# A change to a kernel

A Trainium2 kernel in raw Bass for eight cores. Each change is traced through the code before it is run; then its result is given, and at the end why.

## The inputs

From the reference program:

~~~python
kernel_name = 'mk_recurrent_d1_jaxref_2048_fd1d37'
def setup_inputs(seed: int = 0):
    np.random.seed(seed)
    _w = jnp.asarray
    def _L0_attn_setup():
        import jax, jax.numpy as jnp
        import numpy as np
        N_EMBD = 2048
        N_Q_HEAD = 16
        N_KV_HEADS = 4
        HEAD_SIZE = N_EMBD // N_Q_HEAD
        GROUP = N_Q_HEAD // N_KV_HEADS
        ROPE_BASE = 10000.0
        def apply_rope(x, seq_offset=0):
            B, H, T, D = x.shape
            half = D // 2
            inv_freq = 1.0 / ROPE_BASE ** (jnp.arange(0, half, dtype=jnp.float32) / half)
            pos = jnp.arange(seq_offset, seq_offset + T, dtype=jnp.float32)
            ang = pos[:, None] * inv_freq[None, :]
            cos = jnp.cos(ang)[None, None].astype(x.dtype)
            sin = jnp.sin(ang)[None, None].astype(x.dtype)
            x1, x2 = (x[..., :half], x[..., half:])
            return jnp.concatenate([x1 * cos - x2 * sin, x2 * cos + x1 * sin], axis=-1)
        key = jax.random.key(seed)
        k0, k1, k2, k3, k4 = jax.random.split(key, 5)
        B, T = (4, 2048)
        s = 1.0 / np.sqrt(N_EMBD)
        x = jax.random.normal(k0, (B, T, N_EMBD), dtype=jnp.float32)
        Wq = jax.random.normal(k1, (N_Q_HEAD * HEAD_SIZE, N_EMBD), dtype=jnp.float32) * s
        Wk = jax.random.normal(k2, (N_KV_HEADS * HEAD_SIZE, N_EMBD), dtype=jnp.float32) * s
        Wv = jax.random.normal(k3, (N_KV_HEADS * HEAD_SIZE, N_EMBD), dtype=jnp.float32) * s
        Wp = jax.random.normal(k4, (N_EMBD, N_Q_HEAD * HEAD_SIZE), dtype=jnp.float32) * s
        return {'x': x, 'Wq': Wq, 'Wk': Wk, 'Wv': Wv, 'Wp': Wp}
    _L0_attn_in = _L0_attn_setup()
    def _L0_ffn_setup():
        import jax, jax.numpy as jnp
        import numpy as np
        ZERO_POINT = 128.0
        def _dequant(wq, scale):
            return (wq.astype(jnp.float32) - ZERO_POINT) * scale[:, None]
        key = jax.random.key(seed)
        ks = jax.random.split(key, 7)
        H, I = (2048, 8192)
        B, S = (2, 2048)
        hidden_state = jax.random.normal(ks[0], (B, S, H), dtype=jnp.float32)
        gate_w = jax.random.randint(ks[1], (I, H), 0, 256, dtype=jnp.int32)
        up_w = jax.random.randint(ks[2], (I, H), 0, 256, dtype=jnp.int32)
        down_w = jax.random.randint(ks[3], (H, I), 0, 256, dtype=jnp.int32)
        gate_scale = jax.random.uniform(ks[4], (I,), dtype=jnp.float32) * 0.02
        up_scale = jax.random.uniform(ks[5], (I,), dtype=jnp.float32) * 0.02
        down_scale = jax.random.uniform(ks[6], (H,), dtype=jnp.float32) * 0.02
        return {'hidden_state': hidden_state, 'gate_w': gate_w, 'gate_scale': gate_scale, 'up_w': up_w, 'up_scale': up_scale, 'down_w': down_w, 'down_scale': down_scale}
    _L0_ffn_in = _L0_ffn_setup()
    _d = {
        "L0_attn_x": _L0_attn_in["x"],
        "L0_attn_Wq": _L0_attn_in["Wq"],
        "L0_attn_Wk": _L0_attn_in["Wk"],
        "L0_attn_Wv": _L0_attn_in["Wv"],
        "L0_attn_Wp": _L0_attn_in["Wp"],
        "L0_ffn_gate_w": _L0_ffn_in["gate_w"],
        "L0_ffn_gate_scale": _L0_ffn_in["gate_scale"],
        "L0_ffn_up_w": _L0_ffn_in["up_w"],
        "L0_ffn_up_scale": _L0_ffn_in["up_scale"],
        "L0_ffn_down_w": _L0_ffn_in["down_w"],
        "L0_ffn_down_scale": _L0_ffn_in["down_scale"],
    }
    _x0 = _d["L0_attn_x"]
    _d["L0_attn_x"] = jax.random.normal(jax.random.fold_in(jax.random.key(seed), 1), (8, 2048, 2048), dtype=_x0.dtype)
    del _x0
    return _d
~~~

## The kernel

This version passes the check below. Parts that the changes do not touch are left out, as marked.

~~~python
import numpy as np
from contextlib import ExitStack
import concourse.bass as bass
import concourse.mybir as mybir
from concourse.bass_utils import run_bass_kernel_spmd
from concourse.alu_op_type import AluOpType as OP
F32 = mybir.dt.float32
BF16 = mybir.dt.bfloat16
I32 = mybir.dt.int32
AF = mybir.ActivationFunctionType
AX = mybir.AxisListType.X
T = 2048
CD = 2048
FI = 8192
NT = 16
NCC = 16
NIC = 64
NU = 256
NP = NU // 2
SC = float(1.0 / np.sqrt(128.0))
KB = 1024
SEM_NAMES = (
    ["cst", "msk", "tab", "a_st", "a_mv", "a_sd", "a_rc", "a_mb", "a_xn", "a_tp", "a_ev",
     "kv_mm", "rp", "v_ev", "q_mm", "wv_ld", "prep", "t_sum", "kt_ld", "v_ld",
# ... lines 25 to 31 stand in the diff
    + [f"wq_ld{r}" for r in range(2)] + [f"w_ld{r}" for r in range(2)]
    + [f"qp_ld{r}" for r in range(2)] + [f"y_st{r}" for r in range(2)]
# ... lines 34 to 41 stand in the diff
    return g, tt, h4, 128 * (tt + 1)
def chunks(u):
    s = unit(u)[3]
# ... lines 45 to 50 left out
NS = 128
F16 = mybir.dt.float16
YORD = [0, 1, 2, 3]
CJOBS = ([(cb, jc) for cb in range(4) for jc in YORD[0:2]]
         + [(cb, jc) for jc in YORD[2:4] for cb in range(4)]
         + [(cb, jc) for cq in range(1, 4) for jc in YORD for cb in range(4 * cq, 4 * cq + 4)])
CBANK = [5, 7, 6, 0, 1, 2, 3, 4]
def y_last(jc):
    return max(p for p in range(NP) if unit(2 * p)[1] // 4 == jc)
def step(n):
    return n // 4, n // 2, n % 2, n % 4 >= 2
def early(n):
    return [] if n in (32, 64, 96) else [2 * n]
def late(n):
# ... lines 65 to 70 stand in the diff
    S = {n: es.enter_context(nc.semaphore(n)) for n in SEM_NAMES}
    def din(name, shape, dt):
        return nc.dram_tensor(name, shape, dt, kind="ExternalInput").ap()
    x_d = din("x", [T, CD], F32)
    xT_d = din("xT", [CD, T], F32)
# ... lines 76 to 81 left out
    dw_d = din("dw", [32, 128, 4096], I32)
# ... lines 83 to 85 left out
    cos_d = din("cost", [128, T], F32)
    sin_d = din("sint", [128, T], F32)
    idn_d = din("idn", [128, 128], BF16)
# ... lines 89 to 100 stand in the diff
    idh = small("idh_s", 128, F16)
    msk = small("msk_s", 128, BF16)
    gs_c = small("gs_c", 64)
# ... lines 104 to 109 stand in the diff
    rc = [small(f"rc{r}", 1) for r in range(4)]
    mb = [small(f"mb{r}", 1) for r in range(4)]
    nm2 = [small(f"nm2_{r}", 2) for r in range(4)]
    nm = [small(f"nm{r}", 1) for r in range(4)]
    ls2 = [small(f"ls2_{r}", 2) for r in range(4)]
    ls = [small(f"ls{r}", 1) for r in range(4)]
    rl = [small(f"rl{r}", 1) for r in range(4)]
    def at(name, kb, cols, dt):
        with ExitStack() as tmp:
            if kb:
                tmp.enter_context(nc.sbuf_tensor(f"pad_{name}", [128, int(kb * KB)],
                                                 mybir.dt.uint8))
            return tmp.enter_context(nc.sbuf_tensor(name, [128, cols], dt))
    def bank(name, b, n, dt=F32):
        with ExitStack() as tmp:
            if b:
                tmp.enter_context(nc.psum_tensor(f"pad_{name}", [128, 512 * b], F32))
            return tmp.enter_context(
                nc.psum_tensor(name, [128, (512 if dt == F32 else 1024) * n], dt))
# ... lines 129 to 151 left out
    ga = [at(f"ga{r}", 144 + 2 * r, 512, F32) for r in range(8)]
    KT = at("KT", 176, T, BF16)
    V = at("V", 180, NT * 128, BF16)
    s1 = [at(f"s1_{r}", 184 + 2 * r, 512, F32) for r in range(2)]
    s5 = at("s5", 188, 512, F32)
    rr = at("rr", 190, 512, F32)
    qq = at("qq", 192, 512, F32)
    hs = [at(f"hs{r}", (194, 195, 196, 197, 200, 202, 203, 204)[r], 512, BF16) for r in range(8)]
    qp = [at(f"qp{r}", 198 + r, 512, BF16) for r in range(2)]
    ys = [at(f"ys{r}", 201 + 0.5 * r, 256, BF16) for r in range(2)]
    wp = [at(f"wp{r}", (160, 164, 168, 172, 144, 148, 152, 156)[r], 2048, BF16)
# ... lines 163 to 174 stand in the diff
    o_ps = bank("o_ps", 4, 1)
    X_ps = bank("X_ps", 5, 1)
# ... lines 177 to 184 stand in the diff
        return YC[jc][:, hd * 512:hd * 512 + 512]
    def sync_program(e):
        for tt in range(NT):
# ... lines 188 to 193 left out
        for q in range(64):
            h, jc = q // 4, q % 4
            e.wait_ge(S["rp"], 4 * (16 + q + 1))
            e.dma_start(q_scr[h // 4, :, 4 * jc:4 * jc + 4, h % 4, :],
                        qst[jc][:].rearrange("p (a t) -> p a t", a=4)
                        ).then_inc(S[f"q_st{jc}"], 16)
# ... lines 200 to 207 left out
        for n in range(NS):
# ... lines 209 to 214 left out
            if n in (32, 64, 96):
                load_kt(e, n // 32)
# ... lines 217 to 232 stand in the diff
        store_y(e, NS - 1)
# ... lines 234 to 269 stand in the diff
            e.wait_ge(S["s_mm"], CH0[4 * (b - 1)])
        if b == 0:
# ... lines 272 to 283 left out
    def transpose_p(e, u):
        g, tt, h4, s = unit(u)
# ... lines 286 to 291 left out
                :, 0:tt + 1, (u % 2) * 128:(u % 2) * 128 + 128],
            E[u % 2][:, 0:s]).then_inc(S[f"tr{u % 4}"], 16)
# ... lines 294 to 326 stand in the diff
            e.wait_ge(S[f"xld{t}"], 16)
            e.dma_start(wk[j][:], wk_d[j]).then_inc(S[f"wk_ld{j}"], 16)
# ... lines 329 to 339 left out
        for n in range(NS):
# ... lines 341 to 353 left out
            e.tensor_tensor(qq[:], qq[:], s5[:], OP.add).then_inc(S["c22"], 1)
# ... lines 355 to 357 left out
        e.wait_ge(S["hh"], 4 * 64)
        e.wait_ge(S["c_mm"], 8)
# ... lines 360 to 379 stand in the diff
        e.dma_start(wq[h % 2][:], wq_d[h]).then_inc(S[f"wq_ld{h % 2}"], 16)
    def load_wp(e, cb):
        e.dma_start(wp[cb % 8][:], wp_d[cb]).then_inc(S[f"wp_ld{cb % 8}"], 16)
    def load_w(e, mt):
        e.dma_start(raw[mt % 2][:], (uw_d if mt % 2 else gw_d)[mt // 2]
                    ).then_inc(S[f"w_ld{mt % 2}"], 16)
    def t_sum(e, i, dst, x, y):
        if i > 1:
            e.wait_ge(S["t_sum"], i - 1)
        e.tensor_tensor(dst, x, y, OP.subtract).then_inc(S["t_sum"], 1)
# ... lines 390 to 409 left out
    def ln_tail(e, tt):
# ... lines 411 to 415 left out
        e.scalar_tensor_tensor(mb[tt % 4][:], mv[tt % 4][:, 0:1], -1.0, rc[tt % 4][:],
                               OP.mult, OP.mult).then_inc(S["a_mb"], 1)
    def rope(e, i, ps, jc, dst, scale):
        a, b = t1[i % 2], t2[i % 2]
        c0, c1 = jc * 512, jc * 512 + 512
        e.wait_ge(S[f"cos_ld{jc}"], 32)
        if i >= 2:
            e.wait_ge(S["rp"], 4 * (i - 1))
        e.scalar_tensor_tensor(a[:], ps[:], scale, cos_b[:, c0:c1], OP.mult, OP.mult
                               ).then_inc(S["rp"], 1)
        e.scalar_tensor_tensor(b[0:64, :], ps[64:128, :], scale, sin_b[64:128, c0:c1],
                               OP.mult, OP.mult).then_inc(S["rp"], 1)
        e.scalar_tensor_tensor(b[64:128, :], ps[0:64, :], scale, sin_b[0:64, c0:c1],
                               OP.mult, OP.mult).then_inc(S["rp"], 1)
        e.wait_ge(S["rp"], 4 * i + 3)
        e.tensor_tensor(dst, a[:], b[:], OP.add).then_inc(S["rp"], 1)
    def w_sub(e, mt):
        e.wait_ge(S[f"w_ld{mt % 2}"], 16 * (mt // 2 + 1))
        e.tensor_scalar(raw[mt % 2][:], raw[mt % 2][:], -128.0, None, OP.add
                        ).then_inc(S["w_sub"], 1)
    def w_sums(e, mt, first):
        w, z = raw[mt % 2], ws[mt % 2]
        a11, a12, a21, a22 = (w[:, i * 1024:i * 1024 + 1024] for i in range(4))
        z1, z2, z3, z4 = (z[:, i * 1024:i * 1024 + 1024] for i in range(4))
        e.wait_ge(S["w_sub"], mt + 1)
        if first:
            if mt >= 2:
                e.wait_ge(S["p3"], 2 * (mt - 1))
            e.tensor_tensor(z1, a21, a22, OP.add).then_inc(S["w_sum"], 1)
            e.wait_ge(S["w_sum"], 4 * mt + 1)
            e.tensor_tensor(z2, z1, a11, OP.subtract).then_inc(S["w_sum"], 1)
        else:
            e.tensor_tensor(z3, a11, a21, OP.subtract).then_inc(S["w_sum"], 1)
            e.wait_ge(S["w_sum"], 4 * mt + 2)
            e.tensor_tensor(z4, a12, z2, OP.subtract).then_inc(S["w_sum"], 1)
    def row_max(e, u):
# ... lines 452 to 459 left out
        if len(ch) == 2:
            e.wait_ge(S["mx"], CH0[u + 1])
            e.tensor_tensor(nm[u % 4][:], nm2[u % 4][:, 0:1], nm2[u % 4][:, 1:2],
                            OP.min).then_inc(S["nmin"], 1)
    def normalise(e, u):
        ch, s = chunks(u), unit(u)[3]
        e.wait_ge(S["ex"], CH0[u + 1])
        if len(ch) == 2:
            e.tensor_tensor(ls[u % 4][:], ls2[u % 4][:, 0:1], ls2[u % 4][:, 1:2],
                            OP.add).then_inc(S["lsum"], 1)
# ... lines 470 to 474 left out
        e.tensor_scalar(E[u % 2][:, 0:s], E[u % 2][:, 0:s], rl[u % 4][:], None,
                        OP.mult).then_inc(S["nrm"], 1)
    def h_part(e, n, i, src):
        k2, mt, half, up = step(n)
# ... lines 479 to 491 stand in the diff
            ln_tail(e, tt)
        for c in range(4):
# ... lines 494 to 522 left out
        for n in range(NS):
            k2, mt, half, up = step(n)
# ... lines 525 to 529 left out
            e.tensor_tensor(rr[:], Y_ps[:], s1[n % 2][:], OP.add).then_inc(S["r"], 1)
# ... lines 531 to 538 left out
            e.tensor_tensor(qq[:], Y_ps[:], s1[n % 2][:], OP.add).then_inc(S["q"], 1)
# ... lines 540 to 548 left out
            e.tensor_tensor(rr[:], Z_ps[:], rr[:], OP.add).then_inc(S["c12"], 1)
# ... lines 550 to 553 left out
            e.tensor_tensor(s1[n % 2][:], Y_ps[:], s1[n % 2][:], OP.add
                            ).then_inc(S["c21"], 1)
            if up:
                e.wait_ge(S["c12"], n + 1)
                h_part(e, n, 2, rr)
            if more:
                if half:
# ... lines 561 to 603 stand in the diff
            e.wait_ge(S["a_rc"], tt - 3)
        e.activation(sd[tt % 4][:], mv[tt % 4][:, 1:2], AF.Sqrt, bias=eps_c[:], scale=1.0
                     ).then_inc(S["a_sd"], 1)
    def ln_apply(e, tt):
# ... lines 608 to 610 left out
        e.activation(xnb[tt % 2][:], xr[tt % 4][:], AF.Identity, bias=mb[tt % 4][:],
                     scale=rc[tt % 4][:]).then_inc(S["a_xn"], 1)
    def xnT_evict(e, tt):
        e.wait_ge(S["a_tp"], tt + 1)
        e.activation(XC[tt // 4][:].rearrange("p (c t) -> p c t", c=NCC)[
                         :, :, (tt % 4) * 128:(tt % 4 + 1) * 128],
                     tp[tt % 2][:].rearrange("p (c t) -> p c t", c=NCC),
                     AF.Identity).then_inc(S["a_ev"], 1)
    def v_evict(e, tt):
# ... lines 620 to 623 left out
        e.activation(vst[i][:], jb[i][:], AF.Identity).then_inc(S["v_ev"], 1)
    def kv_store(e, c, i):
        e.wait_ge(S["rp"], 4 * (4 * c + i + 1))
# ... lines 627 to 637 left out
    def y_evict(e, p):
# ... lines 639 to 641 left out
        e.activation(ys[p % 2][:], o_ps[:, 0:256], AF.Identity).then_inc(S["y_ev"], 1)
    def exps(e, u):
# ... lines 644 to 652 left out
        for i, (a, b) in enumerate(ch):
            e.activation(E[u % 2][:, a:b], sc[(CH0[u] + i) % 2][:, 0:b - a], AF.Exp,
                         bias=nm[u % 4][:], accum_out=ls2[u % 4][:, i:i + 1]
                         ).then_inc(S["ex"], 1)
    def gate_part(e, n, i, src):
        k2, mt, half, up = step(n)
        if k2 >= 1:
            e.wait_ge(S["hh"], 4 * (2 * (k2 - 1) + half) + i + 1)
        k = 2 * k2 + h_place(i)[0]
        e.activation(ga[4 * half + i][:], src[:], AF.Silu, scale=gs_c[:, k:k + 1]
                     ).then_inc(S["ga"], 1)
    def scalar_program(e):
        e.dma_start(idh[:], idh_d).then_inc(S["cst"], 16)
        cos_load(e, 0)
        e.dma_start(gs_c[:], gs_d).then_inc(S["tab"], 16)
        e.dma_start(us_c[:], us_d).then_inc(S["tab"], 16)
# ... lines 669 to 675 stand in the diff
            if tt >= 1:
                xnT_evict(e, tt - 1)
# ... lines 678 to 680 left out
        for c in range(4):
            t0 = 4 * c + 4
            if t0 < NT:
                ln_sqrt(e, t0 + 1)
                xnT_evict(e, t0)
# ... lines 686 to 708 left out
        for n in range(NS):
            k2, mt, half, up = step(n)
# ... lines 711 to 713 left out
            e.activation(s1[n % 2][:], X_ps[:], AF.Identity).then_inc(S["s1"], 1)
# ... lines 715 to 720 left out
            e.activation(s5[:], Z_ps[:], AF.Identity).then_inc(S["s5"], 1)
# ... lines 722 to 738 left out
            if not up:
                e.wait_ge(S["c21"], n + 1)
                gate_part(e, n, 3, s1[n % 2])
        exps(e, 2 * NS - 1)
        y_evict(e, NP - 1)
        for j, (cb, jc) in enumerate(CJOBS):
# ... lines 745 to 768 stand in the diff
            e.wait_ge(S["a_ev"], tt - 1)
        for cc in range(NCC):
# ... lines 771 to 773 left out
    def rows_job(e, dst, w, jc, done):
        for cc in range(NCC):
            i = e.matmul(dst[:], w[:, cc * 128:(cc + 1) * 128], xcol(cc, jc * 512, 512),
                         start=(cc == 0), stop=(cc == NCC - 1))
        i.then_inc(done, 1)
# ... lines 779 to 786 left out
    def v_job(e, c, i):
        tt = 4 * c + i
        if tt == 0:
            e.wait_ge(S["wv_ld"], 64)
        e.wait_ge(S["rp"], 4 * tt + 3)
# ... lines 792 to 795 left out
    def product(e, ps, w, blk, x, first, done):
# ... lines 797 to 800 left out
        i.then_inc(done, 1)
    def scores(e, u):
        g, tt, h4, s = unit(u)
# ... lines 804 to 808 left out
        for i, (a, b) in enumerate(chunks(u)):
# ... lines 810 to 812 left out
            for c0 in range(a, b, 512):
                c1 = min(c0 + 512, b)
# ... lines 815 to 820 left out
    def pv(e, p):
        g, tt, h4, s = unit(2 * p)
# ... lines 823 to 834 left out
    def proj_job(e, j):
        cb, jc = CJOBS[j]
        e.wait_ge(S[f"wp_ld{cb % 8}"], 16 * (cb // 8 + 1))
        if cb == 0:
            e.wait_ge(S[f"yc_ld{jc}"], 16)
        if j >= 8:
            e.wait_ge(S["c_ev"], j - 7)
        elif j == 0:
            piece_read(e, NS - 1, 0)
        elif j == 1:
            e.wait_ge(S["c12"], NS)
        elif j == 2:
            e.wait_ge(S["c21"], NS)
        elif j <= 6:
            e.wait_ge(S["ex"], CH0[NU])
        else:
            e.wait_ge(S["y_ev"], NP)
        for hd in range(NCC):
# ... lines 853 to 866 stand in the diff
            x_transposes(e, tt)
        for c in range(4):
# ... lines 869 to 876 left out
        for q in range(64):
            h, jc = q // 4, q % 4
# ... lines 879 to 882 left out
            else:
                e.wait_ge(S["rp"], 4 * (16 + q - 4) + 3)
            rows_job(e, jb[q % 4], wq[h % 2], jc, S["q_mm"])
        e.wait_ge(S["rp"], 4 * 80)
        e.wait_ge(S["msk"], 32)
        for n in range(NS):
            k2, mt, half, up = step(n)
# ... lines 890 to 892 left out
            e.wait_ge(S["w_sub"], mt + 1)
# ... lines 894 to 896 left out
            e.wait_ge(S["w_sum"], 4 * mt + 2)
# ... lines 898 to 903 left out
            e.wait_ge(S["w_sum"], 4 * mt + 3)
# ... lines 905 to 908 left out
            e.wait_ge(S["w_sum"], 4 * mt + 4)
            e.wait_ge(S["s5"], n + 1)
            product(e, Z_ps, z, 3, x["B22"], False, S["p3"])
            e.wait_ge(S["q"], n + 1)
            product(e, Y_ps, w, 3, x["T4"], False, S["p4"])
# ... lines 914 to 916 left out
                scores(e, u)
        for j in range(64):
# ... lines 919 to 945 stand in the diff
            sync_program(e)
        @block.gpsimd
# ... lines 948 to 960 left out
def _consts():
# ... lines 962 to 968 left out
    idh = (ii == jj).astype(np.float16)
    msk = np.where(jj > ii, -1e30, 0.0).astype(ml_dtypes.bfloat16)
    return (np.ascontiguousarray(cos.astype(np.float32)),
            np.ascontiguousarray(sin.astype(np.float32)),
            np.ascontiguousarray(idn), np.ascontiguousarray(idh), np.ascontiguousarray(msk))
def _slabs(w, rows, dt):
    w = np.asarray(w, dt)
    o, i = w.shape
    w = w.reshape(o // rows, rows, i // 128, 128).transpose(0, 3, 2, 1)
    return np.ascontiguousarray(w).reshape(o // rows, 128, (i // 128) * rows)
# ... lines 979 to 987 stand in the diff
           L0_ffn_down_w, L0_ffn_down_scale):
    x = np.ascontiguousarray(np.asarray(L0_attn_x, dtype=np.float32))
    cosf, sinf, idn, idh, msk = _consts()
    common = {
        "wq": _slabs(L0_attn_Wq, 128, np.float32),
        "wk": _slabs(L0_attn_Wk, 128, np.float32),
        "wv": _slabs(L0_attn_Wv, 512, np.float32).reshape(128, 8192),
# ... lines 995 to 1001 stand in the diff
            np.asarray(L0_ffn_up_scale, np.float32).reshape(64, 128).T),
        "ds": np.ascontiguousarray(
            np.asarray(L0_ffn_down_scale, np.float32).reshape(16, 128).T),
        "cost": cosf, "sint": sinf, "idn": idn, "idh": idh, "msk": msk,
    }
    in_maps = [dict(common, x=np.ascontiguousarray(x[b]),
                    xT=np.ascontiguousarray(x[b].T)) for b in range(8)]
# ... lines 1009 to 1017 left out
~~~

## The check

Each version is built for the chip and then run in the instruction-level simulator with its race detector on. The run must end, and the outputs must be finite and agree with the reference within bounds. A version can fail by a data race, a semaphore race, a deadlock, NaN or inf, wrong values, a read of memory that it has not written, or a refusal by the build. The simulator fills memory that was never written with NaN and refuses most reads of bytes that still belong to an earlier tile.

## Change 1, to the kernel above

~~~diff
--- before.py
+++ after.py
@@ -25,7 +25,9 @@
      "p1", "p2", "p3", "p4", "p5", "p6", "p7", "w_sub", "w_sum",
      "s1", "s5", "r", "q", "c22", "c12", "c21", "ga", "hh",
      "s_mm", "pv_mm", "mx", "nmin", "ex", "lsum", "rcl", "nrm", "y_ev",
-     "c_mm", "c_ev", "d_mm", "d_grp", "d_sub", "e_g", "e_sg", "e_o"]
+     "h_t", "c_mm", "c_ev", "d_mm", "d_sub", "d_sum",
+     "d_y1", "d_xa", "d_x1", "d_z1", "d_y2", "d_x2", "d_z2", "d_y3",
+     "e_g", "e_sg", "e_o0", "e_o1"]
     + [f"xld{r}" for r in range(4)] + [f"wk_ld{r}" for r in range(4)]
     + [f"cos_ld{r}" for r in range(4)] + [f"q_st{r}" for r in range(4)]
     + [f"k_st{r}" for r in range(4)] + [f"v_st{r}" for r in range(4)]
@@ -34,8 +36,8 @@
     + [f"yc_ld{r}" for r in range(4)]
     + [f"tr{r}" for r in range(4)] + [f"h_st{r}" for r in range(8)]
     + [f"wp_ld{r}" for r in range(8)] + [f"s_st{r}" for r in range(4)]
-    + [f"hT_ld{r}" for r in range(8)] + [f"wd_ld{r}" for r in range(4)]
-    + [f"xs_ld{r}" for r in range(4)] + [f"o_st{r}" for r in range(4)]
+    + [f"tb_ld{r}" for r in range(11)] + [f"wd_ld{r}" for r in range(3)]
+    + [f"xs_ld{r}" for r in range(2)] + [f"o_st{r}" for r in range(4)]
 )
 def unit(u):
     g, tt, h4 = u // 64, (u % 64) // 4, u % 4
@@ -65,6 +67,19 @@
     return [2 * n, 2 * n + 1] if n in (32, 64, 96) else [2 * n + 1]
 def h_place(i):
     return ((0, 0), (1, 1), (0, 1), (1, 0))[i]
+ND = 64
+HBLK = {"T2": 0, "B11": 1, "T1": 2, "T3": 3, "B21": 4, "B22": 5, "T4": 6}
+HSLOT = {"B11": 0, "B22": 1, "B21": 3, "T1": 0, "T3": 2, "T2": 1, "T4": 3}
+NTB = 11
+def dstep(d):
+    return d // 32, (d // 8) % 4, d % 8
+PARTS = {d: [] for d in range(ND + 1)}
+for _i, _qs in enumerate([[0], [1], [2], [3], [4], [5], [6], [7, 8], [9, 10], [11, 12],
+                          [13, 14], [15]]):
+    PARTS[25 + _i] += [(0, _q) for _q in _qs]
+for _i, _qs in enumerate([[0, 1], [2], [3, 4], [5], [6, 7], [8], [9, 10],
+                          [11, 12, 13, 14, 15]]):
+    PARTS[57 + _i] += [(1, _q) for _q in _qs]
 def build_program():
     nc = bass.Bass("TRN2", target_bir_lowering=False)
     es = ExitStack()
@@ -89,12 +104,12 @@
     idh_d = din("idh", [128, 128], F16)
     msk_d = din("msk", [128, 128], BF16)
     out_d = nc.dram_tensor("out", [CD, T], F32, kind="ExternalOutput").ap()
-    h_scr = nc.dram_tensor("h_scr", [FI, T], BF16, kind="Internal").ap()
+    h_scr = nc.dram_tensor("h_scr", [2, 4, 7, 128, 4096], BF16, kind="Internal").ap()
     s_scr = nc.dram_tensor("s_scr", [CD, T], BF16, kind="Internal").ap()
     k_scr = nc.dram_tensor("k_scr", [4, 128, T], BF16, kind="Internal").ap()
     v_scr = nc.dram_tensor("v_scr", [4, 128, NT, 128], BF16, kind="Internal").ap()
     q_scr = nc.dram_tensor("q_scr", [4, 128, NT, 4, 128], BF16, kind="Internal").ap()
-    y_scr = nc.dram_tensor("y_scr", [4, 128, 16, 512], BF16, kind="Internal").ap()
+    y_scr = nc.dram_tensor("y_scr", [4, 16, 128, 512], BF16, kind="Internal").ap()
     def small(name, cols, dt=F32):
         return es.enter_context(nc.sbuf_tensor(name, [128, cols], dt))
     idn = small("idn_s", 128, BF16)
@@ -104,6 +119,7 @@
     us_c = small("us_c", 64)
     ds_c = small("ds_c", 16)
     eps_c = small("eps_c", 1)
+    zp_c = small("zp_c", 1)
     st = [small(f"st{r}", 24) for r in range(2)]
     mv = [small(f"mv{r}", 2) for r in range(4)]
     sd = [small(f"sd{r}", 1) for r in range(4)]
@@ -163,12 +179,14 @@
           for r in range(8)]
     sst = [at(f"sst{r}", 184 + r, 512, BF16) for r in range(4)]
     YC = [at(f"YC{c}", (64, 80, 32, 96)[YORD.index(c)], 8192, BF16) for c in range(4)]
-    hT = at("hT", 0, NIC * 1024, BF16)
-    wd = [at(f"wd{r}", (128, 140, 148, 156)[r], 4096, BF16) for r in range(4)]
-    xs = [at(f"xs{r}", 164 + 4 * r, 1024, F32) for r in range(4)]
-    sv = [at(f"sv{r}", 180 + 2 * r, 1024, BF16) for r in range(4)]
-    gg = [at(f"gg{r}", 188 + 2 * r, 512, F32) for r in range(4)]
-    oo = [at(f"oo{r}", 196 + 2 * r, 512, F32) for r in range(4)]
+    TR = [at(f"TR{r}", (0, 8, 16, 24, 48, 56, 112, 120, 196, 32, 40)[r], 4096, BF16)
+          for r in range(NTB)]
+    wd = [at(f"wd{r}", (128, 176, 160)[r], 4096, F16) for r in range(3)]
+    wz = [at(f"wz{r}", (136, 168)[r], 4096, F16) for r in range(2)]
+    acc = [at(f"acc{r}", 64 + 4 * r if r < 12 else 144 + 4 * (r - 12), 1024, F32)
+           for r in range(16)]
+    sv = [at(f"sv{r}", 184 + 2 * r, 1024, BF16) for r in range(2)]
+    xs = [at(f"xs{r}", 188 + 4 * r, 1024, F32) for r in range(2)]
     tp = [bank(f"tp{r}", 2 * r, 2, F16) for r in range(2)]
     jb = [bank(f"jb{r}", 4 + r, 1) for r in range(4)]
     sc = [bank(f"sc{r}", 2 * r, 2) for r in range(2)]
@@ -177,8 +195,9 @@
     Y_ps = bank("Y_ps", 6, 1)
     Z_ps = bank("Z_ps", 7, 1)
     c_ps = [bank(f"c_ps{r}", r, 1) for r in range(8)]
-    d_ps = [bank(f"d_ps{r}", r, 1) for r in range(8)]
-    hT3 = hT[:].rearrange("p (i t) -> p i t", i=NIC)
+    DY = [bank(f"DY{r}", (5, 0)[r], 1) for r in range(2)]
+    DX = [bank(f"DX{r}", (7, 1)[r], 1) for r in range(2)]
+    DZ = [bank(f"DZ{r}", (6, 2)[r], 1) for r in range(2)]
     def xcol(cc, t0, n):
         return XC[t0 // 512][:, cc * 512 + t0 % 512:cc * 512 + t0 % 512 + n]
     def y_col(hd, jc):
@@ -217,16 +236,19 @@
             if n >= 2:
                 store_y(e, n - 2)
             if n >= 1 and step(n - 1)[3]:
-                for i in range(4):
-                    store_h(e, n - 1, i)
+                for blk in ("B11", "B22", "B21"):
+                    store_h(e, n - 1, blk)
+            if n >= 5 and n % 4 in (1, 2):
+                for blk in ("T1", "T3", "T2", "T4"):
+                    store_h(e, n - 3, blk)
             if n in (32, 64, 96):
                 load_v(e, n // 32)
             if early(n):
                 transpose_p(e, 2 * n)
         transpose_p(e, 2 * NS - 1)
         store_y(e, NS - 2)
-        for i in range(4):
-            store_h(e, NS - 1, i)
+        for blk in ("B11", "B22", "B21"):
+            store_h(e, NS - 1, blk)
         e.wait_ge(S["p4"], NS)
         if y_last(YORD[2]) < NS - 1:
             load_yc(e, YORD[2])
@@ -234,36 +256,24 @@
         if y_last(YORD[2]) == NS - 1:
             load_yc(e, YORD[2])
         load_yc(e, YORD[3])
+        for n in (NS - 2, NS - 1):
+            for blk in ("T1", "T3", "T2", "T4"):
+                store_h(e, n, blk)
         for r in range(8):
-            e.wait_ge(S[f"h_st{r}"], 16 * 32)
+            e.wait_ge(S[f"h_st{r}"], 16 * (32 if r % 4 == 2 else 64))
         e.wait_ge(S["c_mm"], 16)
-        for ig in (0, 1, 3, 7):
-            load_hT(e, 0, ig)
-        e.wait_ge(S["c_mm"], 52)
-        load_hT(e, 0, 4)
-        e.wait_ge(S["c_mm"], 60)
-        load_hT(e, 0, 2)
-        load_hT(e, 0, 5)
+        for b in range(9):
+            load_tb(e, b)
         e.wait_ge(S["c_mm"], 64)
-        load_hT(e, 0, 6)
-        for r in range(4):
-            e.wait_ge(S[f"s_st{r}"], 16 * 16)
-        for n in range(8):
-            half, st4 = n // 4, n % 4
-            for hl in range(4):
-                hb = 4 * st4 + hl
-                if n > 0:
-                    e.wait_ge(S["e_o"], 8 * (n - 1) + 2 * hl + 2)
-                e.dma_start(xs[hl][:], xT_d[hb * 128:(hb + 1) * 128,
-                                            half * 1024:(half + 1) * 1024]
-                            ).then_inc(S[f"xs_ld{hl}"], 16)
-                e.dma_start(sv[hl][:], s_scr[hb * 128:(hb + 1) * 128,
-                                             half * 1024:(half + 1) * 1024]
-                            ).then_inc(S[f"xs_ld{hl}"], 16)
-            if n == 3:
-                for ig in range(8):
-                    piece_used(e, 24 + ig)
-                    load_hT(e, 1, ig)
+        for b in range(9, 56):
+            if b >= NTB:
+                ph, j = (b - NTB) // 7, (b - NTB) % 7
+                e.wait_ge(S["d_mm"], 7 * (8 * ph + 7) + j + 1)
+            load_tb(e, b)
+    def load_tb(e, b):
+        ph = b // 7
+        e.dma_start(TR[b % NTB][:], h_scr[ph // 4, ph % 4, b % 7]
+                    ).then_inc(S[f"tb_ld{b % NTB}"], 16)
     def load_qp(e, b):
         g, tt = b // 16, b % 16
         if b >= 2:
@@ -294,33 +304,26 @@
     def store_y(e, p):
         g, tt, h4, s = unit(2 * p)
         e.wait_ge(S["y_ev"], p + 1)
-        e.dma_start(y_scr[tt // 4, :, 4 * g + h4:4 * g + h4 + 2,
-                          (tt % 4) * 128:(tt % 4) * 128 + 128],
+        e.dma_start(y_scr[tt // 4, 4 * g + h4:4 * g + h4 + 2, :,
+                          (tt % 4) * 128:(tt % 4) * 128 + 128].rearrange("h p t -> p h t"),
                     ys[p % 2][:].rearrange("p (h t) -> p h t", h=2)
                     ).then_inc(S[f"y_st{p % 2}"], 16)
     def load_yc(e, jc):
         e.wait_ge(S["y_st0"], 16 * (y_last(jc) // 2 + 1))
         e.wait_ge(S["y_st1"], 16 * (y_last(jc) // 2 + 1))
-        e.dma_start(YC[jc][:], y_scr[jc].rearrange("p h t -> p (h t)")
+        e.dma_start(YC[jc][:].rearrange("p (h t) -> p h t", h=16),
+                    y_scr[jc].rearrange("h p t -> p h t")
                     ).then_inc(S[f"yc_ld{jc}"], 16)
-    def store_h(e, n, i):
+    def store_h(e, n, blk):
         k2, mt, half, up = step(n)
-        il, tl = h_place(i)
-        k, jc, b = 2 * k2 + il, 2 * half + tl, 2 * k2 + half
-        e.wait_ge(S["hh"], 4 * b + i + 1)
-        e.dma_start(h_scr[k * 128:(k + 1) * 128, jc * 512:(jc + 1) * 512],
+        b, i = 2 * k2 + half, HSLOT[blk]
+        if blk[0] == "B":
+            e.wait_ge(S["hh"], 4 * b + i + 1)
+        else:
+            e.wait_ge(S["h_t"], 4 * b + ("T1", "T3", "T2", "T4").index(blk) + 1)
+        kk = k2 % 8
+        e.dma_start(h_scr[half, k2 // 8, HBLK[blk], :, kk * 512:kk * 512 + 512],
                     hs[4 * half + i][:]).then_inc(S[f"h_st{4 * half + i}"], 16)
-    def piece_used(e, q):
-        n, ig = q // 8, q % 8
-        if ig < 7:
-            e.wait_ge(S["d_grp"], 7 * n + ig + 1)
-        else:
-            e.wait_ge(S["d_mm"], 8 * n + 8)
-    def load_hT(e, half, ig):
-        e.dma_start(hT3[:, 8 * ig:8 * ig + 8, :],
-                    h_scr[ig * 1024:(ig + 1) * 1024, half * 1024:(half + 1) * 1024]
-                    .rearrange("(i p) t -> p i t", p=128)
-                    ).then_inc(S[f"hT_ld{ig}"], 16)
     def gpsimd_program(e):
         for j in range(4):
             t = (1, 2, 3, 3)[j]
@@ -360,20 +363,59 @@
         for cb in range(4, 8):
             load_wp(e, cb)
         e.wait_ge(S["pv_mm"], NP)
-        e.dma_start(wd[0][:], dw_d[0]).then_inc(S["wd_ld0"], 16)
+        load_wd(e, 0)
         e.wait_ge(S["c_mm"], 16)
         for cb in range(8, 12):
             load_wp(e, cb)
+        load_wd(e, 1)
         e.wait_ge(S["c_mm"], 32)
         for cb in range(12, 16):
             load_wp(e, cb)
-        e.wait_ge(S["c_mm"], 64)
-        for q in range(1, 64):
-            if q >= 4:
-                piece_used(e, q - 4)
-            e.dma_start(wd[q % 4][:], dw_d[q % 32]).then_inc(S[f"wd_ld{q % 4}"], 16)
+        e.wait_ge(S["c_mm"], 48)
+        load_wd(e, 2)
+        for d in range(ND):
+            if 1 <= d and d + 2 < ND:
+                e.wait_ge(S["d_mm"], 7 * d)
+                load_wd(e, d + 2)
+            if d == 24:
+                load_xs(e, 0, 0)
+                load_xs(e, 0, 1)
+            for part in PARTS[d]:
+                pool_part(e, *part)
+        for part in PARTS[ND]:
+            pool_part(e, *part)
         for r in range(4):
-            e.wait_ge(S[f"o_st{r}"], 16 * 16)
+            e.wait_ge(S[f"o_st{r}"], 16 * 8)
+    def pool_part(e, half, q):
+        if on_pool(half, q):
+            add_x(e, half, q)
+        g = 16 * half + q + 2
+        if g < 32:
+            load_xs(e, g // 16, g % 16)
+    def load_wd(e, d):
+        e.dma_start(wd[d % 3][:], dw_d[d % 32]).then_inc(S[f"wd_ld{d % 3}"], 16)
+    def part_done(e, g):
+        e.wait_ge(S[f"e_o{g % 2}"], g // 2 + 1)
+    def load_xs(e, half, q):
+        g = 16 * half + q
+        if g >= 2:
+            part_done(e, g - 2)
+        else:
+            for r in range(4):
+                e.wait_ge(S[f"s_st{r}"], 16 * 16)
+        e.dma_start(xs[g % 2][:], xT_d[q * 128:(q + 1) * 128,
+                                       half * 1024:(half + 1) * 1024]
+                    ).then_inc(S[f"xs_ld{g % 2}"], 16)
+        e.dma_start(sv[g % 2][:], s_scr[q * 128:(q + 1) * 128,
+                                        half * 1024:(half + 1) * 1024]
+                    ).then_inc(S[f"xs_ld{g % 2}"], 16)
+    def on_pool(half, q):
+        return half == 1 and q % 2 == 1
+    def add_x(e, half, q):
+        g = 16 * half + q
+        e.wait_ge(S["e_sg"], g + 1)
+        e.tensor_tensor(acc[q][:], acc[q][:], xs[g % 2][:], OP.add
+                        ).then_inc(S[f"e_o{g % 2}"], 1)
     def load_wq(e, h):
         if h >= 2:
             e.wait_ge(S["q_mm"], 4 * (h - 1))
@@ -479,13 +521,29 @@
         b, k = 2 * k2 + half, 2 * k2 + h_place(i)[0]
         e.wait_ge(S["ga"], 4 * b + i + 1)
         if k2 >= 1:
-            e.wait_ge(S[f"h_st{4 * half + i}"], 16 * k2)
+            e.wait_ge(S[f"h_st{4 * half + i}"], 16 * k2 * (1 if i == 2 else 2))
         e.scalar_tensor_tensor(hs[4 * half + i][:], src[:], us_c[:, k:k + 1], ga[4 * half + i][:],
                                OP.mult, OP.mult).then_inc(S["hh"], 1)
+    def h_diffs(e, n):
+        k2, mt, half, up = step(n)
+        b = 2 * k2 + half
+        b11, b22, b12, b21 = (hs[4 * half + i] for i in range(4))
+        e.wait_ge(S["hh"], 4 * b + 4)
+        e.wait_ge(S[f"h_st{4 * half}"], 16 * (2 * k2 + 1))
+        e.tensor_tensor(b11[:], b12[:], b11[:], OP.subtract).then_inc(S["h_t"], 1)
+        e.wait_ge(S["h_t"], 4 * b + 1)
+        e.tensor_tensor(b12[:], b22[:], b12[:], OP.subtract).then_inc(S["h_t"], 1)
+        e.wait_ge(S["h_t"], 4 * b + 2)
+        e.wait_ge(S[f"h_st{4 * half + 1}"], 16 * (2 * k2 + 1))
+        e.tensor_tensor(b22[:], b22[:], b11[:], OP.subtract).then_inc(S["h_t"], 1)
+        e.wait_ge(S["h_t"], 4 * b + 3)
+        e.wait_ge(S[f"h_st{4 * half + 3}"], 16 * (2 * k2 + 1))
+        e.tensor_tensor(b21[:], b21[:], b22[:], OP.subtract).then_inc(S["h_t"], 1)
     def piece_read(e, n, i):
         k2, mt, half, up = step(n)
         e.wait_ge(S["hh" if up else "ga"], 4 * (2 * k2 + half) + i + 1)
     def vector_program(e):
+        e.memset(zp_c[:], -128.0).then_inc(S["prep"], 1)
         e.memset(eps_c[:], 1e-5).then_inc(S["prep"], 1)
         for tt in range(5):
             ln_head(e, tt)
@@ -561,43 +619,101 @@
                     w_sums(e, mt + 1, False)
                 else:
                     w_sub(e, mt + 1)
+            if n >= 4 and n % 4 < 2:
+                h_diffs(e, n - 2)
+            if n == NS - 1:
+                h_diffs(e, n - 1)
             for u in late(n):
                 row_max(e, u)
             if up:
                 e.wait_ge(S["c21"], n + 1)
                 h_part(e, n, 3, s1[n % 2])
         normalise(e, 2 * NS - 1)
+        h_diffs(e, NS - 1)
         for j, (cb, jc) in enumerate(CJOBS):
             e.wait_ge(S["c_mm"], j + 1)
             if j >= 4:
                 e.wait_ge(S[f"s_st{j % 4}"], 16 * (j // 4))
             e.tensor_copy(sst[j % 4][:], c_ps[CBANK[j % 8]][:]).then_inc(S["c_ev"], 1)
             if j == 60:
-                sub_d(e, 0)
-        sub_d(e, 1)
-        for q in range(64):
-            n, ig = q // 8, q % 8
-            if q + 2 < 64:
-                sub_d(e, q + 2)
-            if ig == 7:
-                for b in range(8):
-                    combine(e, 8 * n + b)
-    def sub_d(e, q):
-        e.wait_ge(S[f"wd_ld{q % 4}"], 16 * (q // 4 + 1))
-        e.tensor_scalar(wd[q % 4][:], wd[q % 4][:], -128.0, None, OP.add
-                        ).then_inc(S["d_sub"], 1)
-    def combine(e, i):
-        n, b = i // 8, i % 8
-        hl, jl = b // 2, b % 2
-        e.wait_ge(S["e_g"], i + 1)
-        e.wait_ge(S[f"xs_ld{hl}"], 32 * (n + 1))
-        if i >= 4:
-            e.wait_ge(S[f"o_st{i % 4}"], 16 * (i // 4))
-        e.tensor_tensor(oo[i % 4][:], gg[i % 4][:], sv[hl][:, jl * 512:jl * 512 + 512],
-                        OP.mult).then_inc(S["e_sg"], 1)
-        e.wait_ge(S["e_sg"], i + 1)
-        e.tensor_tensor(oo[i % 4][:], oo[i % 4][:], xs[hl][:, jl * 512:jl * 512 + 512],
-                        OP.add).then_inc(S["e_o"], 1)
+                d_sums(e, 0, True)
+                d_sums(e, 0, False)
+        for d in range(ND):
+            half, ph, rp = dstep(d)
+            c1, c2 = acc[2 * rp], acc[2 * rp + 1]
+            y, x, z = DY[d % 2], DX[d % 2], DZ[d % 2]
+            if ph:
+                e.wait_ge(S["d_mm"], 7 * d + 1)
+                e.wait_ge(S["d_z2"], d - 7)
+                e.tensor_tensor(c1[:, 512:1024], y[:], c1[:, 512:1024], OP.add
+                                ).then_inc(S["d_y1"], 1)
+            e.wait_ge(S["d_mm"], 7 * d + 2)
+            e.wait_ge(S["d_y1"], d + 1)
+            if ph == 0:
+                e.wait_ge(S["d_x1"], d + 1)
+            e.tensor_tensor(c1[:, 512:1024], x[:], c1[:, 512:1024], OP.add
+                            ).then_inc(S["d_xa"], 1)
+            if ph:
+                e.wait_ge(S["d_y2"], d - 7)
+                e.wait_ge(S["d_y3"], d - 7)
+                e.tensor_tensor(c2[:].rearrange("p (b t) -> p b t", b=2),
+                                x[:, None, :].to_broadcast([128, 2, 512]),
+                                c2[:].rearrange("p (b t) -> p b t", b=2), OP.add
+                                ).then_inc(S["d_x1"], 1)
+            e.wait_ge(S["d_mm"], 7 * d + 3)
+            e.wait_ge(S["d_x1"], d + 1)
+            e.tensor_tensor(c2[:, 512:1024], z[:], c2[:, 512:1024], OP.add
+                            ).then_inc(S["d_z1"], 1)
+            e.wait_ge(S["d_mm"], 7 * d + 4)
+            e.wait_ge(S["d_z1"], d + 1)
+            e.tensor_tensor(c2[:, 512:1024], y[:], c2[:, 512:1024], OP.add
+                            ).then_inc(S["d_y2"], 1)
+            if d + 1 < ND:
+                d_sums(e, d + 1, True)
+            if ph:
+                e.wait_ge(S["d_mm"], 7 * d + 5)
+                e.wait_ge(S["d_x2"], d - 7)
+                e.tensor_tensor(c1[:, 0:512], x[:], c1[:, 0:512], OP.add
+                                ).then_inc(S["d_x2"], 1)
+            if d + 1 < ND:
+                d_sums(e, d + 1, False)
+            e.wait_ge(S["d_mm"], 7 * d + 6)
+            e.wait_ge(S["d_xa"], d + 1)
+            e.tensor_tensor(c1[:, 512:1024], z[:], c1[:, 512:1024], OP.add
+                            ).then_inc(S["d_z2"], 1)
+            e.wait_ge(S["d_mm"], 7 * d + 7)
+            e.wait_ge(S["d_x1"], d + 1)
+            e.tensor_tensor(c2[:, 0:512], y[:], c2[:, 0:512], OP.add
+                            ).then_inc(S["d_y3"], 1)
+            for part in PARTS[d]:
+                combine(e, *part)
+        for part in PARTS[ND]:
+            combine(e, *part)
+    def d_sums(e, d, first):
+        w, z = wd[d % 3], wz[d % 2]
+        a11, a12, a21, a22 = (w[:, i * 1024:i * 1024 + 1024] for i in range(4))
+        z1, z2, z3, z4 = (z[:, i * 1024:i * 1024 + 1024] for i in range(4))
+        e.wait_ge(S["d_sub"], d + 1)
+        if first:
+            if d >= 2:
+                e.wait_ge(S["d_mm"], 7 * (d - 2) + 6)
+            elif d == 1:
+                e.wait_ge(S["c_mm"], 64)
+            e.tensor_tensor(z1, a21, a22, OP.add).then_inc(S["d_sum"], 1)
+            e.wait_ge(S["d_sum"], 4 * d + 1)
+            e.tensor_tensor(z2, z1, a11, OP.subtract).then_inc(S["d_sum"], 1)
+        else:
+            e.tensor_tensor(z3, a11, a21, OP.subtract).then_inc(S["d_sum"], 1)
+            e.wait_ge(S["d_sum"], 4 * d + 2)
+            e.tensor_tensor(z4, a12, z2, OP.subtract).then_inc(S["d_sum"], 1)
+    def combine(e, half, q):
+        g = 16 * half + q
+        e.wait_ge(S["e_g"], g + 1)
+        e.wait_ge(S[f"xs_ld{g % 2}"], 32 * (g // 2 + 1))
+        e.tensor_tensor(acc[q][:], acc[q][:], sv[g % 2][:], OP.mult
+                        ).then_inc(S["e_sg"], 1)
+        if not on_pool(half, q):
+            add_x(e, half, q)
     def ln_sqrt(e, tt):
         e.wait_ge(S["a_mv"], tt + 1)
         if tt >= 4:
@@ -669,7 +785,7 @@
         e.dma_start(ds_c[:], ds_d).then_inc(S["tab"], 16)
         e.dma_start(idn[:], idn_d).then_inc(S["msk"], 16)
         e.dma_start(msk[:], msk_d).then_inc(S["msk"], 16)
-        e.wait_ge(S["prep"], 1)
+        e.wait_ge(S["prep"], 2)
         for tt in range(4):
             ln_sqrt(e, tt)
             ln_apply(e, tt)
@@ -745,24 +861,55 @@
             e.wait_ge(S["c_ev"], j + 1)
             e.dma_start(s_scr[cb * 128:(cb + 1) * 128, jc * 512:(jc + 1) * 512],
                         sst[j % 4][:]).then_inc(S[f"s_st{j % 4}"], 16)
-        for i in range(64):
-            n, b = i // 8, i % 8
-            hb = 4 * (n % 4) + b // 2
-            e.wait_ge(S["d_mm"], i + 1)
-            if i >= 4:
-                e.wait_ge(S["e_sg"], i - 3)
-            e.activation(gg[i % 4][:], d_ps[b][:], AF.Silu, scale=ds_c[:, hb:hb + 1]
+            if j == 48:
+                sub_d(e, 0)
+        for d in range(ND):
+            half, ph, rp = dstep(d)
+            c1, c2 = acc[2 * rp], acc[2 * rp + 1]
+            y, x = DY[d % 2], DX[d % 2]
+            if ph == 0:
+                e.wait_ge(S["d_mm"], 7 * d + 1)
+                if half:
+                    e.wait_ge(S[f"o_st{2 * rp % 4}"], 16 * (2 * rp // 4 + 1))
+                e.activation(c1[:, 512:1024], y[:], AF.Identity).then_inc(S["d_y1"], 1)
+                e.wait_ge(S["d_mm"], 7 * d + 2)
+                if half:
+                    e.wait_ge(S[f"o_st{(2 * rp + 1) % 4}"], 16 * ((2 * rp + 1) // 4 + 1))
+                e.activation(c2[:].rearrange("p (b t) -> p b t", b=2),
+                             x[:, None, :].to_broadcast([128, 2, 512]), AF.Identity
+                             ).then_inc(S["d_x1"], 1)
+            if d >= 1 and dstep(d - 1)[1] == 3:
+                silus(e, d - 1)
+            if d + 1 < ND:
+                sub_d(e, d + 1)
+            if ph == 0:
+                e.wait_ge(S["d_mm"], 7 * d + 5)
+                e.activation(c1[:, 0:512], x[:], AF.Identity).then_inc(S["d_x2"], 1)
+            if d >= 1:
+                for part in PARTS[d - 1]:
+                    out_store(e, *part)
+        silus(e, ND - 1)
+        for part in PARTS[ND - 1] + PARTS[ND]:
+            out_store(e, *part)
+    def sub_d(e, d):
+        e.wait_ge(S[f"wd_ld{d % 3}"], 16 * (d // 3 + 1))
+        e.activation(wd[d % 3][:], wd[d % 3][:], AF.Identity, bias=zp_c[:], scale=1.0
+                     ).then_inc(S["d_sub"], 1)
+    def silus(e, d):
+        half, ph, rp = dstep(d)
+        for i, done in ((0, ("d_x2", "d_z2")), (1, ("d_y2", "d_y3"))):
+            q = 2 * rp + i
+            for sem in done:
+                e.wait_ge(S[sem], d + 1)
+            e.activation(acc[q][:], acc[q][:], AF.Silu, scale=ds_c[:, q:q + 1]
                          ).then_inc(S["e_g"], 1)
-            if i >= 2:
-                out_store(e, i - 2)
-        out_store(e, 62)
-        out_store(e, 63)
-    def out_store(e, i):
-        n, b = i // 8, i % 8
-        hb, t0 = 4 * (n % 4) + b // 2, (n // 4) * 1024 + (b % 2) * 512
-        e.wait_ge(S["e_o"], i + 1)
-        e.dma_start(out_d[hb * 128:(hb + 1) * 128, t0:t0 + 512], oo[i % 4][:]
-                    ).then_inc(S[f"o_st{i % 4}"], 16)
+    def out_store(e, half, q):
+        g = 16 * half + q
+        part_done(e, g)
+        if g >= 4:
+            e.wait_ge(S[f"o_st{g % 4}"], 16 * (g // 4))
+        e.dma_start(out_d[q * 128:(q + 1) * 128, half * 1024:(half + 1) * 1024], acc[q][:]
+                    ).then_inc(S[f"o_st{g % 4}"], 16)
     def x_transposes(e, tt):
         e.wait_ge(S["a_xn"], tt + 1)
         if tt >= 2:
@@ -853,14 +1000,20 @@
             m = e.matmul(c_ps[CBANK[j % 8]][:], wp[cb % 8][:, hd * 128:(hd + 1) * 128],
                          y_col(hd, jc), start=(hd == 0), stop=(hd == NCC - 1))
         m.then_inc(S["c_mm"], 1)
-    def down_mm(e, q, il, b):
-        n, ig = q // 8, q % 8
-        hl, jl = b // 2, b % 2
-        ic = 8 * ig + il
-        return e.matmul(d_ps[b][:], wd[q % 4][:, il * 512 + hl * 128:
-                                              il * 512 + hl * 128 + 128],
-                        hT[:, ic * 1024 + jl * 512:ic * 1024 + jl * 512 + 512],
-                        start=(ic == 0), stop=(ic == NIC - 1))
+    def down_product(e, d, ps, w, blk, h, first):
+        tb = 7 * (d // 8) + HBLK[h]
+        if d % 8 == 0:
+            e.wait_ge(S[f"tb_ld{tb % NTB}"], 16 * (tb // NTB + 1))
+        for kk in range(8):
+            i = e.matmul(ps[:], w[:, blk * 1024 + kk * 128:blk * 1024 + kk * 128 + 128],
+                         TR[tb % NTB][:, kk * 512:kk * 512 + 512],
+                         start=(first and kk == 0), stop=(kk == 7), skip_group_check=True)
+        i.then_inc(S["d_mm"], 1)
+    def bank_free(e, d, sem, b):
+        if d >= 2:
+            e.wait_ge(S[sem], d - 1)
+        else:
+            e.wait_ge(S["c_ev"], 57 + 3 * d + b)
     def tensor_program(e):
         e.wait_ge(S["cst"], 16)
         for tt in range(4):
@@ -919,27 +1072,27 @@
             if j == 3:
                 pv(e, NP - 1)
             proj_job(e, j)
-        for q in range(64):
-            n, ig = q // 8, q % 8
-            e.wait_ge(S["d_sub"], q + 1)
-            e.wait_ge(S[f"hT_ld{ig}"], 16 * (n // 4 + 1))
-            if ig in (0, 7):
-                for b in range(8):
-                    if ig == 0 and n == 0:
-                        e.wait_ge(S["c_ev"], 56 + CBANK.index(b) + 1)
-                    elif ig == 0:
-                        e.wait_ge(S["e_g"], 8 * (n - 1) + b + 1)
-                    for il in range(8):
-                        m = down_mm(e, q, il, b)
-                    if ig == 7:
-                        m.then_inc(S["d_mm"], 1)
-                if ig == 0:
-                    m.then_inc(S["d_grp"], 1)
-            else:
-                for il in range(8):
-                    for b in range(8):
-                        m = down_mm(e, q, il, b)
-                m.then_inc(S["d_grp"], 1)
+        for d in range(ND):
+            w, z = wd[d % 3], wz[d % 2]
+            y, x, zp = DY[d % 2], DX[d % 2], DZ[d % 2]
+            e.wait_ge(S["d_sum"], 4 * d + 2)
+            bank_free(e, d, "d_y3", 0)
+            down_product(e, d, y, z, 1, "T2", True)
+            bank_free(e, d, "d_x2", 1)
+            down_product(e, d, x, w, 0, "B11", True)
+            bank_free(e, d, "d_z2", 2)
+            down_product(e, d, zp, z, 0, "T1", True)
+            e.wait_ge(S["d_sum"], 4 * d + 3)
+            e.wait_ge(S["d_y1"], d + 1)
+            down_product(e, d, y, z, 2, "T3", False)
+            e.wait_ge(S["d_xa"], d + 1)
+            e.wait_ge(S["d_x1"], d + 1)
+            down_product(e, d, x, w, 1, "B21", False)
+            e.wait_ge(S["d_sum"], 4 * d + 4)
+            e.wait_ge(S["d_z1"], d + 1)
+            down_product(e, d, zp, z, 3, "B22", False)
+            e.wait_ge(S["d_y2"], d + 1)
+            down_product(e, d, y, w, 3, "T4", False)
     with nc.Block() as block:
         @block.sync
         def _(e):
@@ -979,9 +1132,9 @@
 def _pairs(w):
     w = np.asarray(w, np.int32).reshape(32, 2, 128, 2, 8, 128).transpose(0, 5, 1, 3, 4, 2)
     return np.ascontiguousarray(w).reshape(32, 128, 4096)
-def _pieces(w):
-    w = np.asarray(w, np.int32).reshape(4, 512, 8, 8, 128).transpose(0, 2, 4, 3, 1)
-    return np.ascontiguousarray(w).reshape(32, 128, 4096)
+def _down(w):
+    w = np.asarray(w, np.int32).reshape(8, 2, 128, 4, 8, 2, 128)
+    return np.ascontiguousarray(w.transpose(3, 0, 6, 1, 5, 4, 2)).reshape(32, 128, 4096)
 _NC_CACHE = [None]
 def kernel(L0_attn_x, L0_attn_Wq, L0_attn_Wk, L0_attn_Wv, L0_attn_Wp,
            L0_ffn_gate_w, L0_ffn_gate_scale, L0_ffn_up_w, L0_ffn_up_scale,
@@ -995,7 +1148,7 @@
         "wp": _slabs(L0_attn_Wp, 128, np.float32),
         "gw": _pairs(L0_ffn_gate_w),
         "uw": _pairs(L0_ffn_up_w),
-        "dw": _pieces(L0_ffn_down_w),
+        "dw": _down(L0_ffn_down_w),
         "gs": np.ascontiguousarray(
             np.asarray(L0_ffn_gate_scale, np.float32).reshape(64, 128).T),
         "us": np.ascontiguousarray(
~~~

### Trace

1. The hunks, in order.
   - SEM_NAMES: `h_t`, `d_sum`, eight `d_*` accumulate semaphores and `e_o0/1` come in; `d_grp`, `e_o` and `hT_ld` go; `tb_ld` ×11, `wd_ld` ×3, `xs_ld` ×2.
   - New tables ND, HBLK, HSLOT, PARTS.
   - `h_scr` is [2,4,7,128,4096]; `y_scr` is relaid.
   - `zp_c` is added. hT, the old wd, gg and oo become TR, wd, wz, acc, sv, xs. `d_ps` becomes DY (5,0), DX (7,1), DZ (6,2).
   - Sync: B and T stores, `load_tb`. Pool: `load_wd`, `load_xs`, `add_x`.
   - Vector: `h_diffs`, `d_sums`, accumulation, `combine`. Scalar: `sub_d`, first-phase copies, `silus`, `out_store`. Tensor: seven products per d. Host: `_down`.

2. Algebra. `d_sums` makes z1=A21+A22, z2=z1-A11, z3=A11-A21, z4=A12-z2. `h_diffs` makes T1=B12-B11, T3=B22-B12, T2=B22-T1, T4=B21-T2.
   - Bank y holds z2·T2, then +z3·T3, then +A22·T4. Bank x holds A11·B11, then +A12·B21. Bank z holds z1·T1, then +z4·B22.
   - c1 low takes final x, which is C11. c1 high takes first y, first x and final z, which is C12. c2 high takes x, first z and second y, which is C22. c2 low takes x and final y, which is C21. All four are Winograd's sums, and T4's sign fits the addition.

3. Layout. `_down` gives block 2·ro+il, with 1024 columns as kk·128+o. Row I = ph·2048+kk·256+il·128+i equals (2·k2+il)·128+i with k2=8·ph+kk, which is what `store_h` writes. `dw_d[d % 32]` is ph·8+rp. z entries are integers of magnitude at most 512, exact in F16. T values round to bf16, a few times 2^-9 relative, which looks tolerable.

4. SBUF, in KiB. TR 0-32, 32-48, 48-64, 112-128, 196-204; acc 64-112 and 144-160; wd 128, 160, 176; wz 136, 168; sv 184-188; xs 188-196. No two overlap.
   - wd1 (over KT and V) loads after c_mm 16, past pv(127) at j==3. wd2 (wp slots 0-1) loads after c_mm 48, when cb 8-11 are done. wz1 waits c_mm 64.
   - TR0-8 wait c_mm 16 and every `h_st`; TR9-10 (YC2) wait c_mm 64. xs over hs0/hs1 loads at d=24 after d_mm 168, which follows tb loads and so the `h_st` waits.
   - What sat at 136-144 is left out; wz0 is written only after c_mm 61.

5. Space. The `at` top is hs7: 205 KiB = 209920 bytes. The small tensors total 1736 bytes raw, or 2752 with each rounded to 32. The sum is at most 212672 against about 208 KiB. `zp_c` fits. With 64-byte rounding the earlier version would already have overflowed.

6. `h_diffs` and stores. Slots 0, 1 and 3 take two stores per block and slot 2 one: 64, 64, 64, 32, matching the final sync wait.
   - First trip: step 2's B stores go out at sync n=3, `h_diffs(2)` at vector n=4, T stores at sync n=5. `h_part(6,0)` waits h_st0≥32, met by that T1 store.
   - Next, `h_part(7,·)` needs T stores at sync n=6. Can sync n=6 be stuck behind vector n=7? Its printed earlier waits are `store_y(4)` and `transpose_p(10)`; pv and normalise appear to run a step behind. Lines 209-214 are left out, so nothing more is claimed.
   - Last: `h_diffs(126)` at n=127, `h_diffs(127)` after `normalise(255)`, both stored after the yc loads. Every block is covered once.

7. In-place hazards. b11 is overwritten after B11's store (`16*(2*k2+1)`). Each later difference waits on `h_t`. `b22` and `b21` wait for their stores. b12 has no B store and is last read by T1, whose completion is waited. B and T stores on one semaphore never overlap, because T's producer waited for B's store.

8. Tile reuse. `load_tb(b)` for b=11 waits d_mm≥7·7+1=50, the last use of tile 0. Product order T2, B11, T1, T3, B21, B22, T4 equals HBLK order. For b=55: ph=6, j=2, d_mm≥388, the third product of d=55. Good.

9. Banks. d=0 waits c_ev 57, 58, 59 for banks 5, 7, 6; d=1 waits 60, 61, 62 for 0, 1, 2, agreeing with CBANK. From d=2, `d_y3`, `d_x2`, `d_z2`≥d-1 name the last readers at d-2.
   - Mid-step, T3 waits `d_y1`, B21 waits `d_xa` and `d_x1`, B22 waits `d_z1`, T4 waits `d_y2`.
   - Could Scalar and Vector read DX together at ph 0? `if ph == 0: e.wait_ge(S["d_x1"], d + 1)` serialises them.
   - Only the first product of each bank starts with clearing; the Trainium skill's PSUM page says later matmuls add where the bit is set, so reading partial sums between them is sound.

10. Semaphores with two incrementing engines.
    - `d_y1` and `d_x1`: Vector at d=7 waits for 8 before its own increments at d=8. At d=32 Scalar's come after d_mm 225, past tensor's waits for 32.
    - `d_x2` is the suspicious one: could Vector's d=8 increment precede Scalar's at d=7? Tensor at d=8 waits only 7. But Vector runs `d_sums(e, 9, True)` first, waiting d_sub≥10, and `sub_d(9)` sits after Scalar's d=7 copy on its queue, which the PSUM page calls strict FIFO. At d=32 `silus(31)` waits d_x2≥32 first. Closed.
    - `e_o1`: Pool's first is g=17 after e_sg 18, past Vector's g=15.

11. Vector chains on acc. c1 high: y1 waits `d_z2`≥d-7, then xa waits `d_y1`, z2 waits `d_xa`. c2: x1 waits `d_y2`, `d_y3`≥d-7; z1 waits `d_x1`, y2 waits `d_z1`, y3 waits `d_x1`. `silus` waits all four final writers.

12. wd and wz. `load_wd(d+2)` waits d_mm 7d, so slot (d-1)%3 is finished. z1 at d waits d_mm 7(d-2)+6, the last use of that wz, B22. `zp_c` is read after prep≥2.

13. Tail and deadlock. PARTS[25] is q0; `silus(24)` at Scalar d=25 gives e_g 2. Half 1 at d=35 waits stores of q6 and q7, q7 issued at the end of Scalar d=33; d=39 waits q15, issued at d=37. Pool at d=32 blocks until Vector ends d=32, which needs wd33, loaded at d=31. At the end xs 27 is loaded by part 25, xs 29 by part 27; no circle. Stores: 32/4=8 per `o_st`.

14. Operand legality. Each Vector add takes at most one PSUM input. Pool touches SBUF only. The int32-to-F16 loads are on Pool, where the DMA page allows casts. F16 stationary against bf16 moving is the least certain operand: the Trainium skill does not say it is refused.

15. Weighing. No fault was met on printed lines. The riskiest access is the shared `d_x2` count guarding DX, closed by `e.wait_ge(S["d_sub"], d + 1)` ahead of Vector's add. Residual doubts are the tight T stores around left-out sync lines, and bf16 rounding of T. The forecast is a pass.

Verdict before the run: it passes the check (chance of passing: 80 in 100).

### Result

The version passed the check. It also gave the right result on a Trainium2 chip.

## Why change 1 passed

A near version failed with a data race:

~~~text
PsumBankConflict: PSUM bank conflict (core 0): DVE READ(DX0) and the earlier Activation READ(DX0) both use PSUM bank 7, partitions 0-31, and nothing orders them: the earlier instruction is Activation instruction #1203 and engine DVE is only synchronized with Activation instructions through #1202.
Prior Instruction I-16440 : ACT Activation out=[dt.float32@acc1_set:[[1024, 128], [1, 1024]]] in=[dt.float32@DX0_set:[[512, 128], [0, 2], [1, 512]], 0, 1, 0] func=ActivationFunctionType.Identity  update:S[d_x1]++1
[cut]
~~~

From that version to this one:

~~~diff
--- before.py
+++ after.py
@@ -378,14 +378,19 @@
                 e.wait_ge(S["d_mm"], 7 * d)
                 load_wd(e, d + 2)
-            for half, q in PARTS[d + 1]:
-                load_xs(e, half, q)
-            for half, q in PARTS[d]:
-                if on_pool(half, q):
-                    add_x(e, half, q)
-        for half, q in PARTS[ND]:
-            if on_pool(half, q):
-                add_x(e, half, q)
+            if d == 24:
+                load_xs(e, 0, 0)
+                load_xs(e, 0, 1)
+            for part in PARTS[d]:
+                pool_part(e, *part)
+        for part in PARTS[ND]:
+            pool_part(e, *part)
         for r in range(4):
             e.wait_ge(S[f"o_st{r}"], 16 * 8)
+    def pool_part(e, half, q):
+        if on_pool(half, q):
+            add_x(e, half, q)
+        g = 16 * half + q + 2
+        if g < 32:
+            load_xs(e, g // 16, g % 16)
     def load_wd(e, d):
         e.dma_start(wd[d % 3][:], dw_d[d % 32]).then_inc(S[f"wd_ld{d % 3}"], 16)
@@ -645,4 +650,6 @@
             e.wait_ge(S["d_mm"], 7 * d + 2)
             e.wait_ge(S["d_y1"], d + 1)
+            if ph == 0:
+                e.wait_ge(S["d_x1"], d + 1)
             e.tensor_tensor(c1[:, 512:1024], x[:], c1[:, 512:1024], OP.add
                             ).then_inc(S["d_xa"], 1)
@@ -900,4 +907,6 @@
         g = 16 * half + q
         part_done(e, g)
+        if g >= 4:
+            e.wait_ge(S[f"o_st{g % 4}"], 16 * (g // 4))
         e.dma_start(out_d[q * 128:(q + 1) * 128, half * 1024:(half + 1) * 1024], acc[q][:]
                     ).then_inc(S[f"o_st{g % 4}"], 16)
~~~

The place most likely to break is the first-phase read of DX by two engines. At `ph == 0`, once `d_mm` reaches 7d+2, Scalar copies `x` into both halves of `c2` and increments `d_x1`, while Vector adds the same `x` into `c1[:, 512:1024]`. Both only read, but the Trainium skill's PSUM page says two different engines must not access one bank × quadrant at once, and it measured ScalarE-read with VectorE-read as a collision on trn2.

`e.wait_ge(S["d_x1"], d + 1)` under `if ph == 0:` makes Vector wait for Scalar's copy.

The near version lacked that wait. Its add waited for `d_mm` and for `d_y1`, which Scalar's preceding copy into `c1` increments. The message fits this: DVE was synchronized through #1202 (likely that `d_y1` copy) but not through #1203, whose printed output is `acc1`, input DX0 and update `d_x1`. The DVE side is likely the `d_xa` add at d=0. The bank is 7, as `(7, 1)[r]` gives.

From `ph` 1 on, Vector does all DX reads, so the wait is needed only at `ph` 0. The near diff also changes the Pool loads and `out_store`, and the message points at neither.

The trace in hindsight. The forecast was right. Step 9 decided it: it asked whether Scalar and Vector could read DX together at `ph` 0 and quoted the line that closes it. Step 15 ranked the shared `d_x2` count as riskiest, while the near run failed at step 9's DX read; step 10's ordering for `d_x2` does hold (`d_sub` ≥ 10 at Vector d=8 comes from `sub_d(9)`, behind Scalar's d=7 copy). Step 4 left 136-144 KiB open and step 6 rested on left-out sync lines. Step 3's bf16 rounding of the T blocks was a guess, as was step 14's F16-with-bf16 matmul. The simulator pass settles these for the check, and the separate correct run settles the result on the chip.

To carry over. When a change splits the reads of one PSUM bank × quadrant between Scalar and Vector, check that a wait or a barrier shows one engine's read complete before the other's read, even though neither writes. A wait on the preceding instruction's semaphore stops one instruction short.
